# A change to a kernel

A Trainium2 kernel in raw Bass. Each change is traced through the code before it is run; then its result is given, and at the end why.

## The inputs

From the reference program:

~~~python
kernel_name = 'mk_prb_d1_jaxref_r8_8cc22e'
~~~

The reference program's inputs, by name, type and shape:

~~~text
L0_attn_x: float32 [32, 256, 128]
L0_attn_Wq: float32 [128, 128]
L0_attn_Wk: float32 [128, 128]
L0_attn_Wv: float32 [128, 256]
L0_attn_Wg: float32 [128, 256]
L0_attn_Wgk: float32 [128, 4]
L0_attn_bgk: float32 [4]
L0_attn_Wo: float32 [256, 128]
L0_attn_gnorm_w: float32 [64]
L0_ffn_gate_w: float32 [128, 8]
L0_ffn_w1: float32 [8, 128, 512]
L0_ffn_b1: float32 [8, 512]
L0_ffn_w2: float32 [8, 512, 128]
L0_ffn_b2: float32 [8, 128]
~~~

## The kernel

This version passes the check below. Parts that the changes do not touch are left out, as marked.

~~~python
from contextlib import ExitStack
import concourse.bass as bass
from concourse import mybir
ALU = mybir.AluOpType
ACT = mybir.ActivationFunctionType
AX = mybir.AxisListType
F32 = mybir.dt.float32
BF16 = mybir.dt.bfloat16
I32 = mybir.dt.int32
F32R = mybir.dt.float32r
P = 128
LN_EPS = 1e-5
RMS_EPS = 1e-5
GATE_NORM = 16.0
MASKED = -1e30
def turn(i, j, d, n):
    return i + (j + d) // n, (j + d) % n
class Chain:
    def __init__(self, eng, sem, per_step):
        self.eng, self.sem, self.per_step = eng, sem, per_step
    def begin(self, step):
        self.base, self.n = step * self.per_step, 0
    def up(self, ins):
        ins.then_inc(self.sem, 1)
        self.n += 1
    def wait(self):
        self.eng.wait_ge(self.sem, self.base + self.n)
    def end(self):
        assert self.n == self.per_step
def build_layer(nc, x, Wq, Wk, Wv, Wg, Wgk, bgk, Wo, gnorm_w, gate_w, w1, b1, w2, b2, out):
    SEQS, SEQ, D = x.shape
    TOKENS = SEQS * SEQ
    TILES = TOKENS // P
    H = Wgk.shape[1]
    DK = Wq.shape[1] // H
    DV = Wv.shape[1] // H
    HV = H * DV
    EXP, _, FF = w1.shape
    FC = FF // P
    NL = EXP + H
    assert D == P and H * DK == P and SEQ == 2 * P and HV == 2 * P and FF == 4 * P
    GT = 4
    GROUPS = TILES // GT
    R = 8
    BLOCKS = TILES + EXP - 1
# ... lines 46 to 51 left out
    TE = TILES * EXP
    TH = TILES * H
# ... lines 54 to 56 left out
    out_rows = out.rearrange("s n d -> (s n) d")
    out_t = out.rearrange("s (k p) d -> p (s k) d", p=P)
# ... lines 59 to 64 stand in the diff
        def ps(name, shape):
            return ctx.enter_context(nc.psum_tensor(name, shape, F32))
        def sem(name):
            return ctx.enter_context(nc.semaphore(name))
# ... lines 69 to 71 left out
        before = sb("before", [P, P], BF16)
# ... lines 73 to 77 left out
        ids = sb("ids", [P, TILES], I32)
# ... lines 79 to 82 left out
        headmask = sb("headmask", [P, HV])
        wq_sb = sb("wq_sb", [P, H * DK])
        wk_sb = sb("wk_sb", [P, H * DK])
        wvg_sb = sb("wvg_sb", [P, 2 * HV])
        w_hi = sb("w_hi", [P, 2 * H * DK + 2 * HV], F32R)
        w_lo = sb("w_lo", [P, 2 * H * DK + 2 * HV], F32R)
# ... lines 89 to 92 left out
        bgk_bc = sb("bgk_bc", [P, H])
# ... lines 94 to 96 left out
        x_all = sb("x_all", [P, TILES, D])
# ... lines 98 to 100 left out
        rstd = sb("rstd", [P, TILES])
        nmr = sb("nmr", [P, TILES])
        xn = [sb(f"xn{q}", [P, GT, D]) for q in range(4)]
        xts = [sb(f"xts{q}", [P, GT * P]) for q in range(2)]
        lmax = sb("lmax", [P, TILES])
        d_all = sb("d_all", [P, TILES, EXP])
        ex = sb("ex", [P, TILES, EXP])
        sumex = sb("sumex", [P, TILES])
        z = sb("z", [P, TILES, H])
        az = sb("az", [P, TH])
        ez = sb("ez", [P, TH])
        l1 = sb("l1", [P, TH])
        g_all = sb("g_all", [P, TH])
# ... lines 114 to 121 stand in the diff
        count = sb("count", [P, KC], BF16)
        count_bc = sb("count_bc", [P, KC, P], BF16)
# ... lines 124 to 127 left out
        slot_f = sb("slot_f", [P, TILES, EXP])
        pos = sb("pos", [P, TILES])
        pos_i = sb("pos_i", [P, TILES], I32)
        extra = sb("extra", [P, TILES, 2])
# ... lines 132 to 137 left out
        xT = [sb(f"xT{j}", [P, SEQ]) for j in range(2)]
        x_hi = [sb(f"x_hi{j}", [P, SEQ], F32R) for j in range(2)]
        x_lo = [sb(f"x_lo{j}", [P, SEQ], F32R) for j in range(2)]
# ... lines 141 to 147 stand in the diff
        gate = [sb(f"gate{j}", [P, 2, HV]) for j in range(2)]
# ... lines 149 to 156 stand in the diff
        rms = sb("rms", [P, 2 * H])
        og = sb("og", [P, 2, HV])
        on = sb("on", [P, 2, HV])
# ... lines 160 to 165 left out
        hid = [t[:].rearrange("p k (c n) -> p (k c) n", n=P) for t in (sq, og)]
        yb = [sb(f"yb{j}", [P, D]) for j in range(2)]
        yw = [sb(f"yw{j}", [P, D]) for j in range(R)]
        psQK = ps("psQK", [P, 512])
        psVG = ps("psVG", [P, 2, 512])
        psKS = ps("psKS", [P, 512])
        psA = ps("psA", [P, 2, 512])
        psO = ps("psO", [P, 512])
        psT = ps("psT", [P, 512])
        ps_logits = psVG[:].rearrange("p a (t n) -> p (a t) n", n=2 * 512 // TILES)
# ... lines 176 to 178 left out
        proj_loaded = sem("proj_loaded")
        w_loaded = sem("w_loaded")
# ... lines 181 to 186 stand in the diff
        scattered = [sem(f"scattered{j}") for j in range(R)]
        pool_consts = sem("pool_consts")
# ... lines 189 to 196 left out
        act_route = sem("act_route")
# ... lines 198 to 212 left out
        vg_ready = sem("vg_ready")
        a_ready = sem("a_ready")
# ... lines 215 to 229 stand in the diff
        s_copied = sem("s_copied")
        gate_ready = sem("gate_ready")
        res_ready = sem("res_ready")
        pool_dec = sem("pool_dec")
        rms_ready = sem("rms_ready")
# ... lines 235 to 240 left out
        gelu_done = sem("gelu_done")
        y_ready = sem("y_ready")
# ... lines 243 to 249 stand in the diff
        def _(sp):
            def load_x(i, q):
                if not (isinstance(i, int) and i == 0):
                    sp.wait_ge(x_loaded[q], i * 16)
                g = i * 4 + q
                sp.dma_start(x_all[:, bass.ds(g * GT, GT), :], x_t[:, bass.ds(g * GT, GT), :]).then_inc(x_loaded[q], 16)
            def store_xt(i, q):
                g = i * 4 + q
                sp.wait_ge(xts_ready, g + 1)
                sp.dma_start(xt_dram[bass.ds(g, 1), :, :].rearrange("a p n -> p (a n)"), xts[q % 2][:]).then_inc(xt_stored[q % 2], 16)
            def norm_step(i, q):
                if not (isinstance(i, int) and i + 2 >= GROUPS // 4):
                    load_x(i + 2, q)
                if not (isinstance(i, int) and i * 4 + q < 1):
                    store_xt(*turn(i, q, -1, 4))
# ... lines 265 to 269 left out
            sp.dma_start(bgk_bc[:], bgk.partition_broadcast(P)).then_inc(small_loaded, 16)
            for a in range(2):
                sp.dma_start(gn_col[a * DV:(a + 1) * DV, :], gnorm_w.rearrange("(d a) -> d a", a=1)).then_inc(small_loaded, 16)
            sp.dma_start(b1_rows[:], b1.rearrange("e (c f) -> (e c) f", f=P)).then_inc(small_loaded, 16)
            sp.dma_start(wo_raw[:], Wo.rearrange("(a p) d -> p a d", p=P)).then_inc(proj_loaded, 16)
            sp.dma_start(wq_sb[:], Wq).then_inc(proj_loaded, 16)
            sp.dma_start(wk_sb[:], Wk).then_inc(proj_loaded, 16)
            sp.dma_start(wvg_sb[:, 0:HV], Wv).then_inc(proj_loaded, 16)
            sp.dma_start(wvg_sb[:, HV:2 * HV], Wg).then_inc(proj_loaded, 16)
            cleared = sorted_dram.rearrange("(p a n) c -> p a n c", p=P, n=BR)
            def clear(i, q):
                sp.dma_start(cleared[:, bass.ds((i - 1) * 4 + q, 1), :, :].rearrange("p a n c -> p (a n) c"), blank[:]).then_inc(sort_cleared, 16)
            sp.wait_ge(blank_made, 2)
            with sp.Fori(1, GROUPS // 4 - 2) as i:
# ... lines 284 to 286 left out
            def load_xt(i, j):
                sp.dma_start(xT[j][:], xt_dram[bass.ds(i, 1), :, j * SEQ:(j + 1) * SEQ].rearrange("a p n -> p (a n)")).then_inc(xT_loaded[j], 16)
            sp.wait_ge(xt_stored[0], 16)
# ... lines 290 to 296 left out
            for q in range(2):
                sp.wait_ge(xt_stored[q], GROUPS // 2 * 16)
            gc_rows = gc_dram.rearrange("(a p) t -> p a t", p=P)
# ... lines 300 to 325 stand in the diff
                    step(i, j)
                    store_res(i - 1, j)
                    e = bass.ds((i - 1) * 2 + j, 1)
                    sp.dma_start(w1b[:, e, 0:FF], w1[e, :, :].rearrange("e d f -> d e f")).then_inc(w_loaded, 16)
                    for c in range(FC):
                        sp.dma_start(w2_sb[:, e, c, :], w2[e, c * P:(c + 1) * P, :].rearrange("e f d -> f e d")).then_inc(w_loaded, 16)
            with sp.Fori(1 + EXP // 2, SEQS // 2 - 1) as i:
                for j in range(2):
                    step(i, j)
                    store_res(i - 1, j)
            for j in range(2):
                store_res(SEQS // 2 - 2, j)
            def load_block(i, j):
                b = i * R + j
                if not (isinstance(i, int) and i == 0):
                    sp.wait_ge(dve_y, (b - R + 1) * Y_N)
                sp.dma_start(xg[j][:], sorted_dram[bass.ds(b * P, P), :]).then_inc(xg_loaded[j], 16)
            for j in range(2):
                sp.wait_ge(placed[j], SEQS // 2 * 32)
            for j in range(R):
                load_block(0, j)
            for j in range(2):
                store_res(SEQS // 2 - 1, j)
            with sp.Fori(1, TURNS - 1) as i:
# ... lines 350 to 353 left out
            for j in range(2):
                sp.wait_ge(res_stored[j], SEQS // 2 * 16)
        @block.gpsimd
        def _(pool):
# ... lines 358 to 371 left out
            def rstd_step(i, q):
                g = i * 4 + q
                pool.wait_ge(dve_stats, (g + 1) * STATS_N)
                nc.gpsimd.tensor_tensor(rstd[:, bass.ds(g * GT, GT)], vpe[q][:], neg_half[:, 0:GT], ALU.pow).then_inc(rstd_ready, 1)
# ... lines 376 to 386 left out
            const(nc.gpsimd.iota(ids[:], pattern=[[P, TILES]], base=0, channel_multiplier=1))
            const(nc.gpsimd.iota(rev_i[:], pattern=[[-1, EXP]], base=EXP, channel_multiplier=0))
            rstd_step(0, 2)
            for h in range(H):
                pool.wait_ge(pool_consts, c[0])
                const(nc.gpsimd.memset(headmask[h * DK:(h + 1) * DK, h * DV:(h + 1) * DV], 1.0))
# ... lines 393 to 397 left out
            nc.gpsimd.memset(blank[:, :, D + 1:D + 2], float(TOKENS)).then_inc(blank_made, 1)
# ... lines 399 to 402 left out
            with pool.Fori(1, GROUPS // 4) as i:
                for q in range(4):
                    rstd_step(i, q)
            def dec(i, j):
                s = i * 2 + j
                pool.wait_ge(gcB_loaded[j], (i + 1) * 16)
                nc.gpsimd.tensor_tensor(gcB[j][:], gcB[j][:],
                                        gc[:, bass.ds(s * 2, 2), :].rearrange("p k h -> p (k h)").unsqueeze(2).to_broadcast([P, 2 * H, P]),
                                        ALU.subtract).then_inc(pool_dec, 1)
                pool.wait_ge(pool_dec, s * 2 + 1)
                pool.sem_inc(tick, 1)
                nc.gpsimd.affine_select(out=gcB[j][:], in_=gcB[j][:], pattern=[[0, 2 * H], [1, P]], compare_op=ALU.is_ge,
# ... lines 415 to 421 stand in the diff
                pool.wait_ge(xn_rows_ready, s + 1)
                pool.wait_ge(rows_ready, (s + 1) * 2)
                pool.sem_inc(tick, 1)
                for k in range(2):
                    nc.gpsimd.indirect_dma_start(out=sorted_dram, out_offset=bass.IndirectOffsetOnAxis(ap=pos_s[j][:, k:k + 1], axis=0),
                                                 in_=rows[j][:, k, :], in_offset=None).then_inc(placed[j], 16)
            def step(i, j):
                rms_turn(*turn(i, j, -1, 2))
                place_rows(i, j)
                dec(*turn(i, j, 2, 2))
            def rms_turn(i, j):
                s = i * 2 + j
                if not (isinstance(i, int) and s == 0):
                    pool.wait_ge(dve_on, s * ON_N)
                rms_step(i, j)
            pool.wait_ge(dve_route, ROUTE["gc"])
# ... lines 438 to 442 left out
            step(0, 1)
            with pool.Fori(1, SEQS // 2 - 1) as i:
                for j in range(2):
                    step(i, j)
            last = SEQS // 2 - 1
# ... lines 448 to 452 left out
            def scatter(i, j):
                b = i * R + j
                pool.wait_ge(dve_y, (b + 1) * Y_N)
                pool.wait_ge(sidx_ready, b + 1)
                pool.sem_inc(tick, 1)
                nc.gpsimd.indirect_dma_start(out=out_rows, out_offset=bass.IndirectOffsetOnAxis(ap=sidx[j][:], axis=0),
                                             in_=yw[j][:], in_offset=None, bounds_check=TOKENS - 1, oob_is_err=False,
                                             compute_op=ALU.add).then_inc(scattered[j], 16)
            for j in range(2):
                pool.wait_ge(res_stored[j], SEQS // 2 * 16)
# ... lines 463 to 472 left out
        def _(pe):
# ... lines 474 to 494 left out
            with pe.Fori(1, GROUPS // 4) as i:
                for q in range(4):
                    logits(*turn(i, q, -2, 4))
# ... lines 498 to 501 left out
            nc.tensor.transpose(psO[:, 2 * P:2 * P + EXP * FC], b1_rows[:], ident[0:EXP * FC, 0:EXP * FC]).then_inc(pe_route, 1)
            pe.wait_ge(pool_consts, POOL_CONSTS)
            pe.wait_ge(dve_route, ROUTE["g"])
            for a in range(2):
                last = nc.tensor.matmul(psO[:, a * P:(a + 1) * P], g_all[:, a * P:(a + 1) * P], upto[:], start=True, stop=True)
            last.then_inc(pe_route, 1)
            nc.tensor.matmul(psQK[:, 0:TH], upto[:], g_all[:], start=True, stop=True)
            nc.tensor.matmul(psQK[:, TH:2 * TH], onesf[:], g_all[:], start=True, stop=True).then_inc(pe_route, 1)
# ... lines 510 to 515 left out
            nc.tensor.matmul(psKS[:, 0:TE], before[:], oh, start=True, stop=False)
            for a in range(KC):
                nc.tensor.matmul(psKS[:, 0:TE], count_bc[:, a, :], band[:, (KC - 1 - a) * P:(2 * KC - 1 - a) * P], start=False, stop=(a == KC - 1))
# ... lines 519 to 521 left out
            def proj(i, j):
                s = i * 2 + j
                pe.wait_ge(hi_ready, s + 1)
                pe.wait_ge(lo_ready, s + 1)
                first = isinstance(i, int) and s == 0
# ... lines 527 to 532 stand in the diff
                last.then_inc(qk_ready, 1)
                if not first:
# ... lines 535 to 540 left out
            def scores(i, j):
                s = i * 2 + j
                pe.wait_ge(qk_copied, s + 1)
                if not (isinstance(i, int) and s == 0):
                    pe.wait_ge(p_ready, s * 2)
# ... lines 546 to 569 stand in the diff
                if not (isinstance(i, int) and s == 0):
                    pe.wait_ge(res_ready, s)
                for k in range(2):
                    for a in range(2):
                        last = nc.tensor.transpose(psT[:, (2 * k + a) * P:(2 * k + a + 1) * P], on[:, k, a * P:(a + 1) * P], ident[:])
                last.then_inc(oT_ps_ready, 1)
# ... lines 576 to 582 left out
                last.then_inc(wo_ready, 1)
            def step(i, j):
# ... lines 585 to 603 stand in the diff
                    step(i, j)
            psXT = [psQK, psKS]
            psY = [psO, psT]
# ... lines 607 to 622 left out
            def layer2(i, j, e):
                b = i * R + j
                pe.wait_ge(gelu_done, b + 1)
                if not (isinstance(i, int) and b < 2):
                    pe.wait_ge(dve_y, (b - 2) * Y_N + 1)
                for c in range(FC):
                    last = nc.tensor.matmul(psY[j % 2][:, 0:D], hid[j % 2][:, c, :],
                                            w2_sb[:, bass.ds(e, 1), c, :].rearrange("p a d -> p (a d)"),
                                            start=(c == 0), stop=(c == FC - 1))
                last.then_inc(y_ready, 1)
            def block_step(i, j):
                layer1(i, j)
                if not (isinstance(i, int) and i * R + j == 0):
                    e = pe.value_load(be[0:1, bass.ds(i * R + j - 1, 1)], min_val=0, max_val=EXP - 1)
                if not (isinstance(i, int) and i * R + j + 1 >= BLOCKS):
                    transpose_rows(*turn(i, j, 1, R))
                if not (isinstance(i, int) and i * R + j == 0):
                    layer2(*turn(i, j, -1, R), e)
            last = SEQS // 2 - 1
# ... lines 642 to 655 stand in the diff
            project_out(last, 1)
            pe.wait_ge(res_ready, SEQS)
            for j in range(2, R):
                block_step(0, j)
            with pe.Fori(1, TURNS - 1) as i:
# ... lines 661 to 666 left out
        def _(act):
# ... lines 668 to 670 left out
            nc.scalar.activation(warm[:], neg_half[:], ACT.Exp)
            def copy_xt(i, q):
# ... lines 673 to 678 left out
                nc.scalar.copy(xts[q % 2][:], psA[:, q % 2, :]).then_inc(xts_ready, 1)
            def norm_tile(to, t):
                return nc.scalar.activation(to, x_all[:, bass.ds(t, 1), :].rearrange("p a d -> p (a d)"), ACT.Identity,
                                            bias=nmr[:, bass.ds(t, 1)], scale=rstd[:, bass.ds(t, 1)])
# ... lines 683 to 690 left out
            def norm_step(i, q):
                apply_norm(i, q)
                if not (isinstance(i, int) and i * 4 + q < 1):
                    copy_xt(*turn(i, q, -1, 4))
            for q in range(4):
                norm_step(0, q)
            with act.Fori(1, GROUPS // 4) as i:
# ... lines 698 to 701 left out
            for j in range(2):
                act.wait_ge(xT_loaded[j], 16)
                nc.scalar.copy(x_hi[j][:], xT[j][:]).then_inc(hi_ready, 1)
            act.wait_ge(dve_route, ROUTE["az"])
            nc.scalar.activation(ez[:], az[:], ACT.Exp, scale=-1.0).then_inc(act_route, 1)
            act.wait_ge(act_route, 1)
            nc.scalar.activation(l1[:], ez[:], ACT.Ln, bias=onesf[:, 0:1]).then_inc(act_route, 1)
            act.wait_ge(pe_route, 2)
            nc.scalar.copy(gcT[:].rearrange("p a t -> p (a t)"), psO[:, 0:2 * P]).then_inc(act_route, 1)
# ... lines 711 to 717 stand in the diff
                s = i * 2 + j
                act.wait_ge(qk_ready, s + 1)
                if not (isinstance(i, int) and s == 0):
                    act.wait_ge(k0_ready, s)
# ... lines 722 to 730 stand in the diff
                act.wait_ge(vg_ready, s + 1)
                if not (isinstance(i, int) and s == 0):
                    act.wait_ge(gate_ready, s)
                nc.scalar.activation(th[:], psVG[:, :, HV:2 * HV], ACT.Tanh, scale=0.5)
            def copy_v(i, j):
                s = i * 2 + j
                if not (isinstance(i, int) and s < 2):
                    act.wait_ge(o_ready, s - 1)
                nc.scalar.copy(v_sb[j][:], psVG[:, :, 0:HV]).then_inc(v_copied, 1)
            def exp_dec(i, j):
                s = i * 2 + j
                act.wait_ge(pool_dec, (s + 1) * 2)
# ... lines 743 to 754 stand in the diff
                if not (isinstance(i, int) and s == 0):
                    act.wait_ge(wo_ready, s)
                nc.scalar.copy(oT[:].rearrange("p a t -> p (a t)"), psT[:]).then_inc(oT_copied, 1)
            def split_hi(i, j):
                act.wait_ge(xT_loaded[j], (i + 1) * 16)
                nc.scalar.copy(x_hi[j][:], xT[j][:]).then_inc(hi_ready, 1)
            def norm_rows(i, j):
                s = i * 2 + j
                if not (isinstance(i, int) and s < 2):
                    act.wait_ge(placed[j], i * 32)
                for k in range(2):
                    last = norm_tile(rows[j][:, k, 0:D], s * 2 + k)
                last.then_inc(xn_rows_ready, 1)
            norm_rows(0, 0)
            copy_qk(0, 0)
# ... lines 770 to 794 stand in the diff
            def copy_rows(i, j):
                b = i * R + j
# ... lines 797 to 799 left out
                nc.scalar.copy(xgT[j % 2][:], psXT[j % 2][:, 0:P]).then_inc(xgT_copied, 1)
            def gelu(i, j):
                b = i * R + j
                act.wait_ge(h_ready, b + 1)
# ... lines 804 to 810 stand in the diff
                last.then_inc(gelu_done, 1)
            def block_step(i, j):
                if not (isinstance(i, int) and i * R + j + 1 >= BLOCKS):
# ... lines 814 to 824 stand in the diff
            for j in range(1, R):
                block_step(0, j)
            with act.Fori(1, TURNS - 1) as i:
# ... lines 828 to 832 left out
        def _(dve):
            c_stats = Chain(dve, dve_stats, STATS_N)
            def statistics(i, q):
                g = i * 4 + q
                c_stats.begin(g)
                dve.wait_ge(x_loaded[q], (i + 1) * 16)
                for k in range(GT):
                    c_stats.up(nc.vector.bn_stats(stats[q][:, k, :], x_all[:, bass.ds(g * GT + k, 1), :].rearrange("p a d -> p (a d)")))
                c_stats.wait()
                dve.sem_inc(tick, 1)
                for k in range(GT):
                    c_stats.up(nc.vector.bn_aggr(mv[q][:, k, :], stats[q][:, k, :]))
                c_stats.wait()
                c_stats.up(nc.vector.tensor_scalar(vpe[q][:], mv[q][:, :, 1], LN_EPS, None, ALU.add))
                c_stats.end()
            def mean_term(i, q):
                g = i * 4 + q
                dve.wait_ge(rstd_ready, g + 1)
                at = bass.ds(g * GT, GT)
                nc.vector.scalar_tensor_tensor(nmr[:, at], mv[q][:, :, 0], -1.0, rstd[:, at], ALU.mult, ALU.mult).then_inc(nmr_ready, 1)
            def norm_step(i, q):
                if not (isinstance(i, int) and i * 4 + q + 1 >= GROUPS):
                    statistics(*turn(i, q, 1, 4))
# ... lines 856 to 870 left out
            def split_lo(i, j):
                s = i * 2 + j
                dve.wait_ge(hi_ready, s + 1)
                nc.vector.tensor_tensor(x_lo[j][:], xT[j][:], x_hi[j][:].bitcast(F32), ALU.subtract).then_inc(lo_ready, 1)
            c = Chain(dve, dve_route, 0)
            c.begin(0)
            def then(ins, name=None):
# ... lines 878 to 880 left out
                c.wait()
            def bc(ap, shape):
                return ap.to_broadcast(shape)
# ... lines 884 to 919 left out
            dve.wait_ge(act_route, 2)
# ... lines 921 to 925 left out
            then(nc.vector.tensor_copy(gcf, psQK[:, 0:TH]), "gc")
# ... lines 927 to 929 left out
            then(nc.vector.tensor_copy(count_bc[:], bc(count[:].unsqueeze(2), [P, KC, P])), "count")
            dve.wait_ge(pe_route, 5)
            then(nc.vector.tensor_scalar(tot_i[:], psT[:, KC:KC + EXP], float(P - 1), None, ALU.add))
# ... lines 933 to 935 left out
            while k < EXP:
                then(nc.vector.tensor_tensor(cb[1 - a][:, EXP:], cb[a][:, EXP:], cb[a][:, EXP - k:2 * EXP - k], ALU.add))
                k, a = 2 * k, 1 - a
            upto_e = cb[a][:, EXP:]
            then(nc.vector.tensor_scalar(base[:], cb[a][:, EXP - 1:2 * EXP - 1], float(P), None, ALU.mult))
            then(nc.vector.tensor_tensor(slot_f[:], psKS[:, 0:TE].rearrange("p (t e) -> p t e", e=EXP),
                                         bc(base[:].unsqueeze(1), [P, TILES, EXP]), ALU.add), "read")
            then(nc.vector.tensor_tensor(slot_f[:], slot_f[:], onehot[:], ALU.mult))
            then(nc.vector.tensor_reduce(pos[:], slot_f[:], AX.X, ALU.add), "all")
            dve.wait_ge(act_route, 6)
            c_late = Chain(dve, dve_late, 8)
            c_late.begin(0)
            def late(ins):
                c_late.up(ins)
                c_late.wait()
            def sort_data():
                late(nc.vector.tensor_copy(pos_i[:], pos[:]))
                late(nc.vector.tensor_copy(extra[:, :, 1], ids[:]))
                dve.wait_ge(act_route, 7)
                late(nc.vector.tensor_reduce(sumex[:], ex[:], AX.X, ALU.add))
                late(nc.vector.reciprocal(extra[:, :, 0], sumex[:]))
            def scale_wo():
                dve.wait_ge(proj_loaded, 16 * 5)
                for a in range(2):
                    nc.vector.tensor_scalar(wo_sb[:, a, :], wo_raw[:, a, :], gn_col[:, 0:1], 0.5, ALU.mult, ALU.mult).then_inc(wo_scaled, 1)
            def block_experts():
                late(nc.vector.tensor_copy(iota_f[:], iota_i[:]))
                late(nc.vector.tensor_tensor(isge[:], bc(iota_f[:, 0:BLOCKS].unsqueeze(2), [P, BLOCKS, EXP - 1]),
                                             bc(upto_e[:, 0:EXP - 1].unsqueeze(1), [P, BLOCKS, EXP - 1]), ALU.is_ge))
                late(nc.vector.tensor_reduce(be_f[:], isge[:], AX.X, ALU.add))
                late(nc.vector.tensor_copy(be[:], be_f[:]))
            def add_extra(i, j):
                s = i * 2 + j
                if not (isinstance(i, int) and s < 2):
# ... lines 970 to 993 stand in the diff
                if not (isinstance(i, int) and s == 0):
                    dve.wait_ge(o_ready, s)
                for k in range(2):
                    dve.wait_ge(a_ready, s * 2 + k + 1)
                    nc.vector.tensor_tensor(pr[:, k, :], psA[:, k, :], E[j][:, k, :], ALU.mult).then_inc(p_ready, 1)
            def decay_k(i, j):
                s = i * 2 + j
                dve.wait_ge(k0_ready, s + 1)
                nc.vector.tensor_tensor(kd[:].rearrange("p (h d) -> p h d", d=DK), psKS[:, 0:P].rearrange("p (h d) -> p h d", d=DK),
                                        bc(e_k[:, bass.ds(s * 2, 1), :].rearrange("p a h -> p (a h)").unsqueeze(2), [P, H, DK]), ALU.mult).then_inc(kd_ready, 1)
# ... lines 1004 to 1010 stand in the diff
                    dve.wait_ge(oT_ps_ready, s)
                c_on.up(nc.vector.tensor_tensor(on[:].rearrange("p k (h d) -> p (k h) d", d=DV), og[:].rearrange("p k (h d) -> p (k h) d", d=DV),
                                                bc(rms[:].unsqueeze(2), [P, 2 * H, DV]), ALU.mult))
                c_on.end()
            def copy_state(i, j):
# ... lines 1016 to 1022 stand in the diff
                dve.wait_ge(v_copied, s + 1)
                nc.vector.scalar_tensor_tensor(gate[j][:], th[:], 1.0, psVG[:, :, HV:2 * HV], ALU.add, ALU.mult).then_inc(gate_ready, 1)
            def residual(i, j):
                s = i * 2 + j
                dve.wait_ge(wo_ready, s + 1)
                if not (isinstance(i, int) and s < 2):
                    dve.wait_ge(res_stored[j], i * 16)
# ... lines 1030 to 1062 stand in the diff
                    step(i, j)
            c_y = Chain(dve, dve_y, Y_N)
            psY = [psO, psT]
            def expert_of(i, j):
                return dve.value_load(be[0:1, bass.ds(i * R + j, 1)], min_val=0, max_val=EXP - 1)
            def copy_w(i, j, e):
# ... lines 1069 to 1071 left out
                nc.vector.tensor_copy(wbuf[j % 4], w1b[:, bass.ds(e, 1), :].rearrange("p a n -> p (a n)")).then_inc(w_copied, 1)
            def weigh(i, j):
                b = i * R + j
                c_y.begin(b)
# ... lines 1076 to 1080 left out
                c_y.up(nc.vector.tensor_tensor(yb[j % 2][:], psY[j % 2][:, 0:D], wbuf[j % 4][:, FF + FC:WB], ALU.add))
                c_y.wait()
# ... lines 1083 to 1098 stand in the diff
            normed(last, 0)
            copy_state(last, 1)
# ... lines 1101 to 1107 stand in the diff
            copy_w(0, 2, expert_of(0, 2))
            e = expert_of(0, 3)
            residual(last, 1)
            def block_step(i, j, e):
                if not (isinstance(i, int) and i * R + j + 3 >= BLOCKS):
                    copy_w(*turn(i, j, 3, R), e)
                if j + 1 < R and not (isinstance(i, int) and i * R + j + 4 >= BLOCKS):
                    e = expert_of(*turn(i, j, 4, R))
# ... lines 1116 to 1119 left out
            with dve.Fori(1, TURNS - 1) as i:
                e = expert_of(*turn(i, 0, 3, R))
# ... lines 1122 to 1128 left out
ROUTE = {"az": 10, "d": 12, "g": 14, "onehot": 17, "gc": 18, "gdiff": 19, "count": 21, "read": 29, "all": 31}
_INS = ["L0_attn_x", "L0_attn_Wq", "L0_attn_Wk", "L0_attn_Wv", "L0_attn_Wg", "L0_attn_Wgk", "L0_attn_bgk", "L0_attn_Wo",
        "L0_attn_gnorm_w", "L0_ffn_gate_w", "L0_ffn_w1", "L0_ffn_b1", "L0_ffn_w2", "L0_ffn_b2"]
def kernel(**inputs):
# ... lines 1133 to 1138 left out
    for name in _INS:
        a = _np.ascontiguousarray(inputs[name])
        arrays[f"in_{name}_dram"] = a
        args.append(nc.dram_tensor(f"in_{name}_dram", a.shape, _mybir.dt.from_np(a.dtype), kind="ExternalInput").ap())
    shape = inputs["L0_attn_x"].shape
    args.append(nc.dram_tensor("out_0_dram", shape, _mybir.dt.float32, kind="ExternalOutput").ap())
# ... lines 1145 to 1147 left out
~~~

## The check

Each version is built for the chip and then run in the instruction-level simulator with its race detector on. The run must end, and the outputs must be finite and agree with the reference within bounds. A version can fail by a data race, a semaphore race, a deadlock, NaN or inf, wrong values, a read of memory that it has not written, or a refusal by the build. The simulator fills memory that was never written with NaN and refuses most reads of bytes that still belong to an earlier tile.

## Change 1, to the kernel above

~~~diff
--- before.py
+++ after.py
@@ -59,6 +59,7 @@
     sorted_dram = nc.dram_tensor("sorted_rows", [ROWS * P, XW], F32).ap()
     xt_dram = nc.dram_tensor("xn_transposed", [GROUPS, P, GT * P], F32).ap()
     gc_dram = nc.dram_tensor("decay_rows", [TH, P], F32).ap()
+    eq_dram = nc.dram_tensor("decay_exp_rows", [TH, P], F32).ap()
     with ExitStack() as ctx:
         def sb(name, shape, dt=F32):
             return ctx.enter_context(nc.sbuf_tensor(name, shape, dt))
@@ -114,8 +115,8 @@
         gc = sb("gc", [P, TILES, H])
         gdiff = sb("gdiff", [P, TH])
         e_k = sb("e_k", [P, TILES, H])
-        e_q = sb("e_q", [P, TILES, H])
         gcT = sb("gcT", [P, 2, P])
+        eqT = sb("eqT", [P, 2, P])
         val = sb("val", [P, TILES, EXP])
         vmax = sb("vmax", [P, TILES])
         onehot = sb("onehot", [P, TILES, EXP], BF16)
@@ -141,7 +142,8 @@
         gcB = [sb(f"gcB{j}", [P, 2 * H, P]) for j in range(2)]
         E = [sb(f"E{j}", [P, 2, H * P]) for j in range(2)]
         qb = sb("qb", [P, 2, H, P])
-        qT1 = [sb(f"qT1{j}", [P, P]) for j in range(2)]
+        eqB = [sb(f"eqB{j}", [P, P]) for j in range(2)]
+        qe = [sb(f"qe{j}", [P, P]) for j in range(2)]
         kT = sb("kT", [P, SEQ])
         v_sb = [sb(f"v_sb{j}", [P, 2, HV]) for j in range(2)]
         th = sb("th", [P, 2, HV])
@@ -149,8 +151,6 @@
         kd = sb("kd", [P, H * DK])
         S_sb = sb("S_sb", [P, HV])
         pr = sb("pr", [P, 2, H * P])
-        inter = sb("inter", [P, HV])
-        oo = sb("oo", [P, 2, HV])
         sq = sb("sq", [P, 2, HV])
         ms = sb("ms", [P, 2 * H])
         msn = sb("msn", [P, 2 * H])
@@ -181,6 +181,8 @@
         xt_stored = [sem(f"xt_stored{q}") for q in range(2)]
         gc_stored = [sem(f"gc_stored{a}") for a in range(2)]
         xT_loaded = [sem(f"xT_loaded{j}") for j in range(2)]
+        eq_stored = [sem(f"eq_stored{a}") for a in range(2)]
+        eqB_loaded = [sem(f"eqB_loaded{j}") for j in range(2)]
         gcB_loaded = [sem(f"gcB_loaded{j}") for j in range(2)]
         res_stored = [sem(f"res_stored{j}") for j in range(2)]
         xg_loaded = [sem(f"xg_loaded{j}") for j in range(R)]
@@ -215,15 +217,15 @@
         k0_ready = sem("k0_ready")
         s_ready = sem("s_ready")
         o_ready = sem("o_ready")
-        inter_ready = sem("inter_ready")
+        qe_ready = sem("qe_ready")
         oT_ps_ready = sem("oT_ps_ready")
         wo_ready = sem("wo_ready")
         qk_copied = sem("qk_copied")
         v_copied = sem("v_copied")
-        o_copied = sem("o_copied")
+        sq_ready = sem("sq_ready")
         e_ready = sem("e_ready")
         oT_copied = sem("oT_copied")
-        dve_comb = sem("dve_comb")
+        dve_ms = sem("dve_ms")
         p_ready = sem("p_ready")
         kd_ready = sem("kd_ready")
         dve_on = sem("dve_on")
@@ -243,7 +245,7 @@
         dve_y = sem("dve_y")
         STATS_N = 9
         W_LOADS = 1 + EXP * (1 + FC)
-        COMB_N, ON_N, Y_N = 5, 2, 2
+        MS_N, ON_N, Y_N = 2, 2, 2
         LAST = SEQS - 1
         block = ctx.enter_context(nc.Block())
         @block.sync
@@ -300,26 +302,41 @@
             sp.wait_ge(act_route, 3)
             for a in range(2):
                 sp.dma_start(gc_rows[:, a, :], gcT[:, a, :]).then_inc(gc_stored[a], 16)
+            eq_rows = eq_dram.rearrange("(a p) t -> p a t", p=P)
+            sp.wait_ge(act_route, 6)
+            for a in range(2):
+                sp.dma_start(eq_rows[:, a, :], eqT[:, a, :]).then_inc(eq_stored[a], 16)
             sp.wait_ge(gc_stored[0], 16)
             def load_gc(i, j):
                 s = i * 2 + j
                 sp.dma_start(gcB[j][:].rearrange("p h t -> p (h t)"),
                              gc_dram[bass.ds(s * 2 * H, 2 * H), :].rearrange("r t -> (r t)").partition_broadcast(P)).then_inc(gcB_loaded[j], 16)
+            def load_eq(i, j):
+                s = i * 2 + j
+                for h in range(H):
+                    sp.dma_start(eqB[j][h * DK:(h + 1) * DK, :],
+                                 eq_dram[bass.ds((s * 2 + 1) * H + h, 1), :].rearrange("r t -> (r t)").partition_broadcast(DK)).then_inc(eqB_loaded[j], 16)
             def store_res(i, j):
                 s = i * 2 + j
                 sp.wait_ge(res_ready, s + 1)
                 sp.dma_start(out_t[:, bass.ds(s * 2, 2), :], res[j][:]).then_inc(res_stored[j], 16)
             for j in range(2):
                 load_gc(0, j)
+            sp.wait_ge(eq_stored[0], 16)
+            for j in range(2):
+                load_eq(0, j)
             def step(i, j):
                 s = i * 2 + j
                 sp.wait_ge(lo_ready, s + 1)
                 load_xt(i + 1, j)
                 sp.wait_ge(e_ready, s + 1)
                 load_gc(i + 1, j)
+                sp.wait_ge(qe_ready, s + 1)
+                load_eq(i + 1, j)
             for j in range(2):
                 step(0, j)
             sp.wait_ge(gc_stored[1], 16)
+            sp.wait_ge(eq_stored[1], 16)
             sp.dma_start(w1b[:, :, FF + FC:WB], b2.partition_broadcast(P)).then_inc(w_loaded, 16)
             with sp.Fori(1, 1 + EXP // 2) as i:
                 for j in range(2):
@@ -415,7 +432,7 @@
                                         fill=MASKED, base=0, channel_multiplier=-1).then_inc(pool_dec, 1)
             def rms_step(i, j):
                 s = i * 2 + j
-                pool.wait_ge(dve_comb, (s + 1) * COMB_N)
+                pool.wait_ge(dve_ms, (s + 1) * MS_N)
                 nc.gpsimd.tensor_tensor(rms[:], msn[:], neg_half[:, 0:2 * H], ALU.pow).then_inc(rms_ready, 1)
             def place_rows(i, j):
                 s = i * 2 + j
@@ -527,6 +544,7 @@
                 parts = [(x_hi[j], w_hi), (x_hi[j], w_lo), (x_lo[j], w_hi)]
                 if not first:
                     pe.wait_ge(qk_copied, s)
+                    pe.wait_ge(qe_ready, s)
                 for a in range(2):
                     for n, (xp, wp) in enumerate(parts):
                         last = nc.tensor.matmul(psQK[:, a * SEQ:(a + 1) * SEQ], wp[:, a * P:(a + 1) * P], xp[:], start=(n == 0), stop=(n == 2))
@@ -546,24 +564,29 @@
                 for k in range(2):
                     nc.tensor.matmul(psA[:, k, :], kT[:, k * P:(k + 1) * P], qb[:, k, :, :].rearrange("p h t -> p (h t)"),
                                      start=True, stop=True).then_inc(a_ready, 1)
-                if not (isinstance(i, int) and s == 0):
-                    pe.wait_ge(dve_comb, (s - 1) * COMB_N + 1)
                 nc.tensor.transpose(psKS[:, 0:P], kT[:, 0:P], ident[:]).then_inc(k0_ready, 1)
-            def outputs(i, j):
+            def state(i, j):
                 s = i * 2 + j
                 pe.wait_ge(kd_ready, s + 1)
                 pe.wait_ge(v_copied, s + 1)
                 nc.tensor.matmul(psKS[:, HV:2 * HV], kd[:], v_sb[j][:, 0, :], start=True, stop=True).then_inc(s_ready, 1)
+            def own_half(i, j, k):
+                s = i * 2 + j
+                pe.wait_ge(p_ready, s * 2 + k + 1)
+                for h in range(H):
+                    last = nc.tensor.matmul(psO[:, k * HV + h * DV:k * HV + (h + 1) * DV], pr[:, k, h * P:(h + 1) * P],
+                                            v_sb[j][:, k, h * DV:(h + 1) * DV], start=(k == 0 and h == 0), stop=(k == 1 and h == H - 1),
+                                            skip_group_check=True)
+                return last
+            def outputs(i, j):
+                s = i * 2 + j
                 if not (isinstance(i, int) and s == 0):
-                    pe.wait_ge(o_copied, s)
-                for k in range(2):
-                    pe.wait_ge(p_ready, s * 2 + k + 1)
-                    for h in range(H):
-                        last = nc.tensor.matmul(psO[:, k * HV + h * DV:k * HV + (h + 1) * DV], pr[:, k, h * P:(h + 1) * P],
-                                                v_sb[j][:, k, h * DV:(h + 1) * DV], start=True, stop=True)
-                last.then_inc(o_ready, 1)
+                    pe.wait_ge(dve_on, (s - 1) * ON_N + 1)
+                own_half(i, j, 0)
                 pe.wait_ge(s_copied, s + 1)
-                nc.tensor.matmul(psKS[:, 0:HV], qT1[j][:], S_sb[:], start=True, stop=True).then_inc(inter_ready, 1)
+                pe.wait_ge(qe_ready, s + 1)
+                nc.tensor.matmul(psO[:, HV:2 * HV], qe[j][:], S_sb[:], start=False, stop=False, skip_group_check=True)
+                own_half(i, j, 1).then_inc(o_ready, 1)
             def transpose_on(i, j):
                 s = i * 2 + j
                 pe.wait_ge(dve_on, (s + 1) * ON_N)
@@ -585,19 +608,22 @@
                 scores(i, j)
                 project_out(*turn(i, j, -2, 2))
                 proj(*turn(i, j, 1, 2))
+                state(i, j)
+                transpose_on(*turn(i, j, -1, 2))
                 outputs(i, j)
-                transpose_on(*turn(i, j, -1, 2))
             pe.wait_ge(w_split, 6)
             pe.wait_ge(dve_route, ROUTE["gdiff"])
             proj(0, 0)
             pe.wait_ge(dve_route, ROUTE["read"])
             scores(0, 0)
             proj(0, 1)
+            state(0, 0)
             outputs(0, 0)
             scores(0, 1)
             proj(1, 0)
+            state(0, 1)
+            transpose_on(0, 0)
             outputs(0, 1)
-            transpose_on(0, 0)
             pe.wait_ge(wo_scaled, 2)
             with pe.Fori(1, SEQS // 2 - 1) as i:
                 for j in range(2):
@@ -642,14 +668,14 @@
             step(last, 0)
             scores(last, 1)
             project_out(last - 1, 1)
+            state(last, 1)
+            transpose_on(last, 0)
             outputs(last, 1)
-            transpose_on(last, 0)
             project_out(last, 0)
             pe.wait_ge(dve_late, 8)
             pe.wait_ge(w_loaded, W_LOADS * 16)
             pe.wait_ge(gate_ready, SEQS)
             transpose_rows(0, 0)
-            pe.wait_ge(dve_comb, LAST * COMB_N + 1)
             block_step(0, 0)
             transpose_on(last, 1)
             block_step(0, 1)
@@ -711,7 +737,7 @@
             nc.scalar.copy(w1b[:, :, FF:FF + FC], psO[:, 2 * P:2 * P + EXP * FC].rearrange("p (e c) -> p e c", c=FC)).then_inc(act_route, 1)
             act.wait_ge(dve_route, ROUTE["gdiff"])
             nc.scalar.activation(e_k[:].rearrange("p t h -> p (t h)"), gdiff[:], ACT.Exp).then_inc(act_route, 1)
-            nc.scalar.activation(e_q[:].rearrange("p t h -> p (t h)"), gc[:].rearrange("p t h -> p (t h)"), ACT.Exp).then_inc(act_route, 1)
+            nc.scalar.activation(eqT[:].rearrange("p a t -> p (a t)"), psO[:, 0:2 * P], ACT.Exp).then_inc(act_route, 1)
             act.wait_ge(dve_route, ROUTE["d"])
             nc.scalar.activation(ex[:], d_all[:], ACT.Exp).then_inc(act_route, 1)
             def copy_qk(i, j):
@@ -722,9 +748,6 @@
                 for h in range(H):
                     r = slice(h * DK, (h + 1) * DK)
                     nc.scalar.activation(qb[r, :, h, :], psQK[r, 0:SEQ].rearrange("p (k t) -> p k t", k=2), ACT.Copy, scale=float(DK) ** -0.5)
-                if not (isinstance(i, int) and s < 2):
-                    act.wait_ge(inter_ready, s - 1)
-                nc.scalar.activation(qT1[j][:], psQK[:, P:SEQ], ACT.Copy, scale=float(DK) ** -0.5)
                 nc.scalar.copy(kT[:], psQK[:, SEQ:2 * SEQ]).then_inc(qk_copied, 1)
             def tanh(i, j):
                 s = i * 2 + j
@@ -743,12 +766,12 @@
                 if not (isinstance(i, int) and s < 2):
                     act.wait_ge(p_ready, (s - 1) * 2)
                 nc.scalar.activation(E[j][:].rearrange("p k n -> p (k n)"), gcB[j][:].rearrange("p h t -> p (h t)"), ACT.Exp).then_inc(e_ready, 1)
-            def copy_o(i, j):
+            def square(i, j):
                 s = i * 2 + j
                 act.wait_ge(o_ready, s + 1)
                 if not (isinstance(i, int) and s == 0):
-                    act.wait_ge(dve_on, (s - 1) * ON_N + 1)
-                nc.scalar.copy(oo[:].rearrange("p k n -> p (k n)"), psO[:]).then_inc(o_copied, 1)
+                    act.wait_ge(dve_ms, (s - 1) * MS_N + 1)
+                nc.scalar.activation(sq[:].rearrange("p k n -> p (k n)"), psO[:], ACT.Square).then_inc(sq_ready, 1)
             def copy_oT(i, j):
                 s = i * 2 + j
                 act.wait_ge(oT_ps_ready, s + 1)
@@ -770,25 +793,25 @@
             tanh(0, 0)
             copy_v(0, 0)
             exp_dec(0, 0)
+            def step(i, j):
+                s = i * 2 + j
+                square(*turn(i, j, -1, 2))
+                if not (isinstance(i, int) and s + 2 > LAST):
+                    split_hi(*turn(i, j, 2, 2))
+                exp_dec(*turn(i, j, 1, 2))
+                norm_rows(*turn(i, j, 1, 2))
+                copy_qk(*turn(i, j, 1, 2))
+                tanh(*turn(i, j, 1, 2))
+                copy_v(*turn(i, j, 1, 2))
+                copy_oT(*turn(i, j, -1, 2))
+            split_hi(1, 0)
+            norm_rows(0, 1)
             copy_qk(0, 1)
             tanh(0, 1)
             copy_v(0, 1)
-            def step(i, j):
-                exp_dec(*turn(i, j, 1, 2))
-                if not (isinstance(i, int) and i * 2 + j + 3 > LAST):
-                    split_hi(*turn(i, j, 3, 2))
-                copy_qk(*turn(i, j, 2, 2))
-                tanh(*turn(i, j, 2, 2))
-                copy_v(*turn(i, j, 2, 2))
-                norm_rows(*turn(i, j, 2, 2))
-                copy_o(*turn(i, j, 1, 2))
-                copy_oT(i, j)
-            split_hi(1, 0)
-            norm_rows(0, 1)
-            copy_o(0, 0)
-            step(0, 0)
+            exp_dec(0, 1)
             step(0, 1)
-            with act.Fori(1, SEQS // 2 - 2) as i:
+            with act.Fori(1, SEQS // 2 - 1) as i:
                 for j in range(2):
                     step(i, j)
             psXT = [psQK, psKS]
@@ -804,7 +827,7 @@
                 if not (isinstance(i, int) and b < 2):
                     act.wait_ge(y_ready, b - 1)
                 if isinstance(i, int) and b < 2:
-                    act.wait_ge(*[(dve_comb, SEQS * COMB_N), (dve_on, SEQS * ON_N)][b])
+                    act.wait_ge(*[(dve_ms, SEQS * MS_N), (dve_on, SEQS * ON_N)][b])
                 for c in range(FC):
                     last = nc.scalar.activation(hid[j % 2][:, c, :], psVG[:, j % 2, c * P:(c + 1) * P], ACT.Gelu,
                                                 bias=wbuf[j % 4][:, FF + c:FF + c + 1])
@@ -814,11 +837,10 @@
                     copy_rows(*turn(i, j, 1, R))
                 gelu(i, j)
             last = SEQS // 2 - 1
-            step(last - 1, 0)
-            step(last - 1, 1)
-            exp_dec(last, 1)
-            copy_o(last, 1)
+            step(last, 0)
+            square(last, 0)
             copy_oT(last, 0)
+            square(last, 1)
             copy_rows(0, 0)
             block_step(0, 0)
             copy_oT(last, 1)
@@ -970,24 +992,25 @@
                     dve.wait_ge(placed[j], i * 32)
                 nc.vector.tensor_copy(pos_s[j][:], pos_i[:, bass.ds(s * 2, 2)]).then_inc(rows_ready, 1)
                 nc.vector.tensor_copy(rows[j][:, :, D:XW], extra[:, bass.ds(s * 2, 2), :]).then_inc(rows_ready, 1)
-            c_comb = Chain(dve, dve_comb, COMB_N)
+            c_ms = Chain(dve, dve_ms, MS_N)
             c_on = Chain(dve, dve_on, ON_N)
-            def combine(i, j):
-                s = i * 2 + j
-                c_comb.begin(s)
-                dve.wait_ge(inter_ready, s + 1)
-                c_comb.up(nc.vector.tensor_tensor(inter[:].rearrange("p (h d) -> p h d", d=DV), psKS[:, 0:HV].rearrange("p (h d) -> p h d", d=DV),
-                                                  bc(e_q[:, bass.ds(s * 2 + 1, 1), :].rearrange("p a h -> p (a h)").unsqueeze(2), [P, H, DV]), ALU.mult))
-                c_comb.wait()
-                dve.wait_ge(o_copied, s + 1)
-                c_comb.up(nc.vector.tensor_tensor(oo[:, 1, :], inter[:], oo[:, 1, :], ALU.add))
-                c_comb.wait()
-                c_comb.up(nc.vector.tensor_tensor(sq[:], oo[:], oo[:], ALU.mult))
-                c_comb.wait()
-                c_comb.up(nc.vector.tensor_reduce(ms[:], sq[:].rearrange("p k (h d) -> p (k h) d", d=DV), AX.X, ALU.add))
-                c_comb.wait()
-                c_comb.up(nc.vector.tensor_scalar(msn[:], ms[:], 1.0 / DV, RMS_EPS, ALU.mult, ALU.add))
-                c_comb.end()
+            def mean_square(i, j):
+                s = i * 2 + j
+                c_ms.begin(s)
+                dve.wait_ge(sq_ready, s + 1)
+                c_ms.up(nc.vector.tensor_reduce(ms[:], sq[:].rearrange("p k (h d) -> p (k h) d", d=DV), AX.X, ALU.add))
+                c_ms.wait()
+                if not (isinstance(i, int) and s == 0):
+                    dve.wait_ge(rms_ready, s)
+                c_ms.up(nc.vector.tensor_scalar(msn[:], ms[:], 1.0 / DV, RMS_EPS, ALU.mult, ALU.add))
+                c_ms.end()
+            def scale_q(i, j):
+                s = i * 2 + j
+                dve.wait_ge(eqB_loaded[j], (i + 1) * 16 * H)
+                dve.wait_ge(qk_copied, s + 1)
+                if not (isinstance(i, int) and s < 2):
+                    dve.wait_ge(o_ready, s - 1)
+                nc.vector.scalar_tensor_tensor(qe[j][:], psQK[:, P:SEQ], float(DK) ** -0.5, eqB[j][:], ALU.mult, ALU.mult).then_inc(qe_ready, 1)
             def probs(i, j):
                 s = i * 2 + j
                 dve.wait_ge(e_ready, s + 1)
@@ -1004,7 +1027,8 @@
             def normed(i, j):
                 s = i * 2 + j
                 c_on.begin(s)
-                c_on.up(nc.vector.tensor_tensor(og[:], oo[:], gate[j][:], ALU.mult))
+                dve.wait_ge(sq_ready, s + 1)
+                c_on.up(nc.vector.tensor_tensor(og[:].rearrange("p k n -> p (k n)"), psO[:], gate[j][:].rearrange("p k n -> p (k n)"), ALU.mult))
                 c_on.wait()
                 dve.wait_ge(rms_ready, s + 1)
                 if not (isinstance(i, int) and s == 0):
@@ -1016,7 +1040,7 @@
                 s = i * 2 + j
                 dve.wait_ge(s_ready, s + 1)
                 if not (isinstance(i, int) and s == 0):
-                    dve.wait_ge(inter_ready, s)
+                    dve.wait_ge(o_ready, s)
                 nc.vector.tensor_tensor(S_sb[:], psKS[:, HV:2 * HV], headmask[:], ALU.mult).then_inc(s_copied, 1)
             def make_gate(i, j):
                 s = i * 2 + j
@@ -1030,33 +1054,39 @@
                 nc.vector.tensor_tensor(res[j][:], psT[:, 0:2 * D].rearrange("p (k d) -> p k d", d=D), x_all[:, bass.ds(s * 2, 2), :],
                                         ALU.add).then_inc(res_ready, 1)
             make_gate(0, 0)
+            scale_q(0, 0)
             probs(0, 0)
             decay_k(0, 0)
             sort_data()
             copy_state(0, 0)
             make_gate(0, 1)
+            scale_q(0, 1)
             split_lo(1, 0)
             add_extra(0, 0)
             add_extra(0, 1)
             scale_wo()
-            combine(0, 0)
+            mean_square(0, 0)
             probs(0, 1)
             decay_k(0, 1)
             normed(0, 0)
             copy_state(0, 1)
+            scale_q(1, 0)
+            make_gate(1, 0)
             split_lo(1, 1)
-            make_gate(1, 0)
             block_experts()
             c_late.end()
             def step(i, j):
-                combine(*turn(i, j, -1, 2))
+                s = i * 2 + j
+                mean_square(*turn(i, j, -1, 2))
+                probs(i, j)
                 decay_k(i, j)
-                probs(i, j)
-                split_lo(*turn(i, j, 2, 2))
+                residual(i - 1, j)
                 normed(*turn(i, j, -1, 2))
                 copy_state(i, j)
-                residual(i - 1, j)
+                scale_q(*turn(i, j, 1, 2))
                 make_gate(*turn(i, j, 1, 2))
+                if not (isinstance(i, int) and s + 2 > LAST):
+                    split_lo(*turn(i, j, 2, 2))
                 add_extra(i, j)
             with dve.Fori(1, SEQS // 2 - 1) as i:
                 for j in range(2):
@@ -1083,16 +1113,9 @@
                 c_y.up(nc.vector.tensor_scalar(yw[j][:], yb[j % 2][:], xg[j][:, D:D + 1], None, ALU.mult))
                 c_y.end()
             last = SEQS // 2 - 1
-            combine(last - 1, 1)
-            probs(last, 0)
-            decay_k(last, 0)
-            normed(last - 1, 1)
-            copy_state(last, 0)
-            make_gate(last, 1)
-            residual(last - 1, 0)
-            add_extra(last, 0)
+            step(last, 0)
             add_extra(last, 1)
-            combine(last, 0)
+            mean_square(last, 0)
             probs(last, 1)
             decay_k(last, 1)
             residual(last - 1, 1)
@@ -1101,7 +1124,7 @@
             dve.wait_ge(w_loaded, W_LOADS * 16)
             dve.wait_ge(p_ready, SEQS * 2)
             copy_w(0, 0, expert_of(0, 0))
-            combine(last, 1)
+            mean_square(last, 1)
             copy_w(0, 1, expert_of(0, 1))
             normed(last, 1)
             residual(last, 0)
~~~

### Trace

1. Hunks in order.
 - DRAM `eq_dram` added. `e_q` goes and `eqT` comes. `qT1`, `inter` and `oo` go; `eqB` and `qe` come.
 - Semaphores `eq_stored`, `eqB_loaded`, `qe_ready`, `sq_ready`, `dve_ms` (MS_N 2) replace the comb, inter and o_copied ones.
 - SP stores `eqT` and loads `eqB` per head. Pool's `rms_step` waits on `dve_ms`.
 - PE: `proj` also waits on `qe_ready`, `scores` loses its comb wait, `state` is split out, and the inter product accumulates into `psO`. `transpose_on` moves before `outputs`.
 - ACT: `eqT` is Exp of `psO`, `square` replaces `copy_o`, and the steps are reordered.
 - DVE: `mean_square`, `scale_q`, `normed` from `psO`, and a reordered step.

2. Sizes. `gcT` is `[P, 2, P]` and `gc_dram` is `[TH, P]`, so TH = 256. Added per partition: eqT 1 KiB, eqB 1 KiB, qe 1 KiB. Removed: qT1 1 KiB, inter 1 KiB, oo 2 KiB, and e_q 1 KiB. SBUF shrinks. With H = 4: TILES 64, SEQS 32, DK 32, DV 64.

3. Does `eqT` hold the same numbers as `e_q`? `psO` = `g_all.T @ upto` and `psQK` = `upto.T @ g_all`, so one is the other transposed. Row `(s*2+1)*H+h` is the second tile's head h, broadcast to partitions h*DK onward, and `psQK[:, P:SEQ]` holds q by those partitions. Scaling q by row before the product with the head-masked `S_sb` equals scaling the result. The values agree.

4. Could `psO` be overwritten before `eqT` reads it? PE's next printed `psO` write is `outputs(0,0)`, after `p_ready` 1. DVE raises that after `dve.wait_ge(act_route, 6)`, and eqT is the sixth increment (ez, l1, gcT, w1b, e_k, eqT). Lines 510 to 515 are left out; no claim rests on them.

5. eqB traffic. SP waits act_route 6, stores, waits `eq_stored[0]` (rows 0–127, sequences 0–15) for the loads of s = 0..3, and `eq_stored[1]` before the loop. `eqB_loaded[j]` gains 4×16 per turn and DVE waits `(i + 1) * 16 * H`: 64, 128, and finally 16×64. The next four DMAs start only after `qe_ready, s + 1`, itself raised after the full count, so no partial sum can satisfy a wait. The same wait protects the old eqB bytes.

6. The accumulation group in `psO`. The first matmul, `start=(k == 0 and h == 0)`, clears the bits of the whole 2 KiB bank; the Trainium skill's PSUM page says clear bits make a later unflagged matmul overwrite. Heads 1..3 of k = 0 overwrite columns 64..255. The `qe` matmul overwrites 256..511 and sets the bits, then `own_half(…, 1)` adds. No second start occurs in the group. All outputs cover 128 partitions, so quadrant granularity does no harm. `skip_group_check=True` relies on behaviour not printed.

7. Who protects `psO` between sequences? `outputs(s)` waits `(s - 1) * ON_N + 1`, the first op of `normed(s-1)`, which itself waited `sq_ready` s. Both ACT and DVE have therefore finished reading, and they never read the bank together. At s = 1 the value is 1. At the tail, `layer2(0,0)` follows `transpose_on(last, 1)`, which waits dve_on 64.

8. `psQK` now has two readers. `scale_q(s)` waits `qk_copied, s + 1`; `proj(s+1)` waits `qe_ready` s+1. ACT cannot start on the next q before that projection. At the end `transpose_rows(0, 0)` follows the `qe_ready` 32 wait of `outputs(last, 1)`.

9. Removed comb waits. They guarded reads of `psKS[:, 0:HV]` by the inter product, now gone. Remaining readers: `decay_k`, covered by PE's `kd_ready` wait in `state`, and `copy_state`, covered by `s_copied` in `outputs`. Both precede the next `scores` transpose and block_step(0,0).

10. `split_hi` has only an `xT_loaded` wait, and its distance changed from 3 to 2. Could it overwrite `x_hi[j]` under `proj(s)`? In ACT step s, `square(s-1)` comes first and waits o_ready = s, raised by `outputs(s-1)`, which PE issues after `proj(s)`; the PE page says matmuls complete in program order. The first one, `split_hi(1, 0)`, follows `copy_qk(0, 0)`, which waited qk_ready 1. `split_lo` inherits this through hi_ready.

11. Other reuse.
 - `sq`: dve_ms (s-1)*2+1 is the reduce that reads it.
 - `msn`: rms_ready s.
 - `qe[j]`: o_ready s-1 covers outputs(s-2).
 - `S_sb`: o_ready s.
 - `hid` on sq and og: dve_ms 64, dve_on 64.
 - `gate`: `normed(s)` follows sq_ready s+1; ACT's `tanh(s+1)`, earlier, waited gate_ready s+1. For s = 31 no such tanh exists, but DVE has waited on its own later `c_ms` and `c_on` increments, and the queue is strict FIFO.

12. Deadlock, middle step s. PE `scores(s)` needs qk_copied s+1 from ACT step s-1. DVE's probs and decay_k follow. `project_out(s-2)` needs copy_oT(s-2), last in ACT step s-1, fed by PE's transpose in step s-1. `proj(s+1)` needs scale_q(s) and split_lo(s+1), both in DVE step s-1. `state(s)` needs decay_k(s). `transpose_on(s-1)` needs residual(s-2), then normed(s-1), whose rms comes from Pool after mean_square(s-1). `outputs(s)` needs copy_state(s), which follows normed. `scale_q(s+1)` needs ACT's copy_qk(s+1), which needs exp_dec(s+1) (Pool step s-1) and proj(s+1), already issued before `state`. No edge points backward.

13. First trip: scale_q(0,1) needs qk_copied 2, hence proj(0,1), issued before state(0,0) and needing only qe_ready 1. ACT's split_hi(1,0) needs SP's load, which needs lo_ready 1. square(0) needs outputs(0,0), which needs copy_state(0,0), placed before mean_square(0,0). Parts of Pool's prologue are left out.

14. Last trip: ACT loops i = 1..14, then step(15,0) skips split_hi since 30+2 > 31. copy_oT(last,0) precedes square(last,1), and PE's transpose_on(last,0) precedes outputs(last,1): consistent. DVE's normed(last,0) and residual(last-1,1) feed that transpose before mean_square(last,1).

15. Legality: `scale_q` and `normed` each take one PSUM input and write SBUF; Square reads PSUM on ACT; Pool gets no PSUM operand. All allowed.

16. No fault found. The riskiest access is the shared `psO` bank, closed by `pe.wait_ge(dve_on, (s - 1) * ON_N + 1)` and the single start. What remains is unseen lines and the group-check flag. The forecast is a pass.

Verdict before the run: it passes the check (chance of passing: 84 in 100).

### Result

The version passed the check.

## Why change 1 passed

A near version deadlocked:

~~~text
DeadlockException: Deadlock detected!
simulate(): machine quiescent with 18 timeline(s) still parked — deadlock:
  Core 0: DVE waits for PE, PE waits for DVE.
  The program has branches, so an instruction said to be still to come may never run.
  Core 0: DVE is stuck at I-4384 (TensorTensor, kernel.py:1044): s_ready (Sem167) is 0 and must be >= 1. PE I-1488 (Matmult, kernel.py:572) would add 1, but comes 14 instructions after I-1472, where PE is stuck; 5 more instructions would add to it.
[cut]
~~~

From that version to this one:

~~~diff
--- before.py
+++ after.py
@@ -839,5 +839,5 @@
             last = SEQS // 2 - 1
             step(last, 0)
-            square(last - 1 + 1, 0)
+            square(last, 0)
             copy_oT(last, 0)
             square(last, 1)
@@ -1055,9 +1055,9 @@
                                         ALU.add).then_inc(res_ready, 1)
             make_gate(0, 0)
+            scale_q(0, 0)
             probs(0, 0)
             decay_k(0, 0)
             sort_data()
             copy_state(0, 0)
-            scale_q(0, 0)
             make_gate(0, 1)
             scale_q(0, 1)
~~~

The tightest place is the prologue. On DVE, `scale_q(0, 0)` stands before `copy_state(0, 0)`; both wait on PE work that surrounds `proj(0, 1)`. For s = 1, `proj` runs `pe.wait_ge(qe_ready, s)`, so it needs `qe_ready` 1, which only `scale_q(0, 0)` raises. PE issues `state(0, 0)`, the source of `s_ready`, after `proj(0, 1)`.

In the passing order, `scale_q(0, 0)` needs only the `eqB` loads and `qk_copied` 1, neither of which depends on `copy_state`. It raises `qe_ready`, `proj(0, 1)` runs, `state(0, 0)` raises `s_ready`, and `copy_state(0, 0)` proceeds.

The near version placed `scale_q(0, 0)` after `copy_state(0, 0)`. Its run stopped with DVE at I-4384, where `s_ready` is 0 and must be 1; PE's I-1488 would add it but lies behind I-1472. The message does not name I-1472's semaphore; the code makes it likely the `qe_ready` wait in `proj(0, 1)`.

The deciding rule comes from the code, and the message agrees: an instruction behind a blocked wait on its own queue cannot run, so it cannot free the other queue whose later instruction would end that wait. In the loop, DVE's step s - 1 already issues `scale_q(s)` before step s's `copy_state(s)`, so the circle does not recur.

The trace in hindsight. Steps 12 and 13, on deadlock, decided it. Step 13 reached the critical wait but never said that `scale_q(0, 0)` precedes `copy_state(0, 0)`, the order the near version broke.

Step 13 is false in "needing only qe_ready 1": `proj(0, 1)` also waits `hi_ready` 2, `lo_ready` 2 and `qk_copied` 1. Step 10 closes the first `split_hi` with "which waited qk_ready 1"; `qk_ready` is raised after the Q and K matmuls, before `vg_ready`. The printed wait that covers the whole projection is `act.wait_ge(vg_ready, s + 1)` in `tanh(0, 0)`.

Step 9 names the wrong reader: the removed waits guarded the read of `psKS[:, 0:HV]` by DVE's `combine`, where PE had written the inter product. Step 4's "no claim rests on them" is too strong, since its answer holds only if the left-out lines 510 to 515 do not write `psO`.

Steps 4, 6 and 13 leaned on left-out lines or behaviour not printed; the pass settles `skip_group_check` for this kernel. No chip run exists.

To carry over. When a change makes a projection wait on a new consumer of the previous projection's bank, check in the prologue that the consumer is issued ahead of every wait, on its own queue, for work that the other engine issues after that projection.
